# A change to a kernel

A Trainium2 kernel in Tile for eight cores. Each change is traced through the code before it is run; then its result is given, and at the end why.

## The inputs

From the reference program:

~~~python
kernel_name = 'mk_recurrent_d2_jaxref_r8_4f5700'
~~~

The reference program's inputs, by name, type and shape, before any split over the cores:

~~~text
L0_attn_x: bfloat16 [16, 256, 128]
L0_attn_Wq: bfloat16 [128, 512]
L0_attn_Wk: bfloat16 [128, 512]
L0_attn_Wv: bfloat16 [128, 128]
L0_attn_Wg: bfloat16 [128, 128]
L0_attn_Wgk1: bfloat16 [128, 16]
L0_attn_Wgk2: bfloat16 [16, 512]
L0_attn_bgk2: bfloat16 [512]
L0_attn_Wo: bfloat16 [128, 128]
L0_attn_gnw: bfloat16 [32]
L0_ffn_Wg: bfloat16 [8, 128]
L0_ffn_W1: bfloat16 [8, 512, 128]
L0_ffn_b1: bfloat16 [8, 512]
L0_ffn_Wo: bfloat16 [128, 256]
L0_ffn_bo: bfloat16 [128]
L1_attn_w_qkv: bfloat16 [128, 384]
L1_attn_w_proj: bfloat16 [128, 128]
L1_ffn_router_w: bfloat16 [16, 128]
L1_ffn_router_bias: bfloat16 [16]
L1_ffn_bank_mag: bfloat16 [16, 128, 256]
L1_ffn_bank_freq: bfloat16 [16, 128, 256]
L1_ffn_bank_phase: bfloat16 [16, 256]
L1_ffn_bank_down: bfloat16 [16, 256, 128]
L1_ffn_norm_w: bfloat16 [128]
~~~

## The kernel

This version passes the check below.

~~~python
from concourse import mybir
import concourse.bass as bass
F32 = mybir.dt.float32
BF = mybir.dt.bfloat16
U32 = mybir.dt.uint32
ACT = mybir.ActivationFunctionType
ALU = mybir.AluOpType
AX = mybir.AxisListType
def input_shard_spec():
    return {"L0_attn_x": (("core_a", "core_b", "hbm"), None, None)}
def bc(ap, axis, n):
    u = ap.unsqueeze(axis)
    shp = list(u.shape)
    shp[axis] = n
    return u.to_broadcast(shp)
def kernel(tc, ins, outs):
    nc = tc.nc
    out = outs[0]
    V, S, G, T = nc.vector, nc.scalar, nc.gpsimd, nc.tensor
    mm = T.matmul
    PI2 = 6.283185307179586
    MAGIC = 12582912.0
    F16 = mybir.dt.float16
    ENG = mybir.EngineType
    with (
        tc.sbuf_pool(name="const", bufs=1) as cp,
        tc.sbuf_pool(name="work", bufs=1) as wp,
        tc.sbuf_pool(name="roll", bufs=3) as rp,
        tc.psum_pool(name="ps", bufs=3) as pp,
        tc.psum_pool(name="pf", bufs=3) as pf,
        tc.psum_pool(name="pl", bufs=2) as pl,
    ):
        def ps(shape, dt=F32, name="ps"):
            return pp.tile(shape, dt, name=name, tag="A")
        def psf(shape, dt=F32, name="psf"):
            return pf.tile(shape, dt, name=name, tag="F")
        def psl(shape, dt=F32, name="psl"):
            return pl.tile(shape, dt, name=name, tag="L")
        x_sb = cp.tile([128, 4, 128], BF, name="x_sb")
        nc.sync.dma_start(out=x_sb[:], in_=ins["L0_attn_x"][:, :, :].rearrange("b (t p) d -> p (b t) d", p=128))
        wgk1 = cp.tile([128, 16], BF, name="wgk1")
        nc.scalar.dma_start(out=wgk1[:], in_=ins["L0_attn_Wgk1"][:, :])
        wgk2 = cp.tile([17, 512], BF, name="wgk2")
        nc.scalar.dma_start(out=wgk2[0:16, :], in_=ins["L0_attn_Wgk2"][:, :])
        nc.scalar.dma_start(out=wgk2[16:17, :], in_=ins["L0_attn_bgk2"][:].unsqueeze(0))
        gw = cp.tile([8, 128], BF, name="gw")
        nc.sync.dma_start(out=gw[:], in_=ins["L0_ffn_Wg"][:, :])
        w1t = wp.tile([128, 1, 4096], BF, name="w1t", tag="t8d")
        nc.sync.dma_start_transpose(out=w1t[:], in_=ins["L0_ffn_W1"][:, :, :].rearrange("e h d -> (e h) d"))
        stack = cp.tile([89, 128], BF, name="stack")
        nc.sync.dma_start(out=stack[0:8, :], in_=ins["L0_ffn_Wg"][:, :])
        nc.sync.dma_start(out=stack[57:89, :], in_=ins["L0_ffn_b1"][:, :].rearrange("e (c p) -> (e c) p", p=128))
        nc.sync.dma_start(out=stack[8:24, :], in_=ins["L1_ffn_router_w"][:, :])
        nc.sync.dma_start(out=stack[24:56, :], in_=ins["L1_ffn_bank_phase"][:, :].rearrange("n (c p) -> (n c) p", p=128))
        nc.sync.dma_start(
            out=stack[56:57, :].rearrange("o (r q) -> o r q", r=4),
            in_=bc(ins["L0_attn_gnw"][:].unsqueeze(0), 1, 4),
        )
        w1a = wp.tile([128, 8, 256], BF, name="w1a", tag="ev0")
        b1t = wp.tile([1, 8, 256], BF, name="b1t", tag="ev1")
        b1r = b1t[:]
        nc.sync.dma_start(out=b1r, in_=ins["L0_ffn_b1"][:, 0:256].unsqueeze(0))
        wq = cp.tile([128, 512], BF, name="wq")
        nc.scalar.dma_start(out=wq[:], in_=ins["L0_attn_Wq"][:, :])
        wk = cp.tile([128, 512], BF, name="wk")
        nc.scalar.dma_start(out=wk[:], in_=ins["L0_attn_Wk"][:, :])
        wvg = cp.tile([128, 256], BF, name="wvg")
        nc.sync.dma_start(out=wvg[:, 0:128], in_=ins["L0_attn_Wv"][:, :])
        nc.sync.dma_start(out=wvg[:, 128:256], in_=ins["L0_attn_Wg"][:, :])
        wot = cp.tile([128, 2, 128], BF, name="wot")
        nc.sync.dma_start_transpose(out=wot[:], in_=ins["L0_ffn_Wo"][:, :])
        wo_a = cp.tile([128, 128], BF, name="wo_a")
        nc.sync.dma_start(out=wo_a[:], in_=ins["L0_attn_Wo"][:, :])
        bo_bc = cp.tile([128, 128], BF, name="bo_bc")
        nc.sync.dma_start(out=bo_bc[:], in_=ins["L0_ffn_bo"][:].partition_broadcast(128))
        wqkv = cp.tile([128, 384], BF, name="wqkv")
        nc.sync.dma_start(out=wqkv[:], in_=ins["L1_attn_w_qkv"][:, :])
        wpr = cp.tile([128, 128], BF, name="wpr")
        nc.sync.dma_start(out=wpr[:], in_=ins["L1_attn_w_proj"][:, :])
        rb_bc = cp.tile([128, 16], BF, name="rb_bc")
        nc.sync.dma_start(out=rb_bc[:], in_=ins["L1_ffn_router_bias"][:].partition_broadcast(128))
        nw_bc = cp.tile([128, 128], BF, name="nw_bc")
        nc.sync.dma_start(out=nw_bc[:], in_=ins["L1_ffn_norm_w"][:].partition_broadcast(128))
        S.preload_act_table_set("softplus")
        idf = cp.tile([128, 128], F32, name="idf")
        G.memset(idf[:], 0.0)
        G.affine_select(out=idf[:], in_=idf[:], pattern=[[-1, 128]], compare_op=ALU.not_equal, fill=1.0, base=0, channel_multiplier=1)
        idb = cp.tile([128, 128], BF, name="idb")
        G.tensor_copy(idb[:], idf[:])
        mhalf = cp.tile([128, 16], F32, name="mhalf")
        G.memset(mhalf[:], -0.5)
        ones1 = cp.tile([1, 128], BF, name="ones1")
        G.memset(ones1[:], 1.0 / 128)
        cen = cp.tile([128, 128], BF, name="cen")
        V.tensor_scalar(out=cen[:], in0=idf[:], scalar1=-1.0 / 128, scalar2=None, op0=ALU.add)
        wm = cp.tile([128, 512], BF, name="wm")
        V.memset(wm[:], 1.0)
        lrT = wp.tile([17, 512], BF, name="lrT")
        G.memset(lrT[:], 1.0)
        def rsqrt_dve(x, yi, a):
            V.tensor_scalar(out=yi[:], in0=x[:].bitcast(mybir.dt.int32), scalar1=1, scalar2=None, op0=ALU.logical_shift_right)
            V.tensor_scalar(out=yi[:], in0=yi[:], scalar1=-1.0, scalar2=float(0x5F3759DF), op0=ALU.mult, op1=ALU.add)
            yf = yi[:].bitcast(F32)
            for _ in range(2):
                V.tensor_tensor(a[:], yf, yf, ALU.mult)
                V.scalar_tensor_tensor(out=a[:], in0=a[:], scalar=0.5, in1=x[:], op0=ALU.mult, op1=ALU.mult)
                V.scalar_tensor_tensor(out=yf, in0=a[:], scalar=1.5, in1=yf, op0=ALU.subtract, op1=ALU.mult)
            return yf
        def rsqrt_pool(dst, src, n, mul, add):
            G.tensor_scalar(out=dst, in0=src, scalar1=mul, scalar2=add, op0=ALU.mult, op1=ALU.add)
            G.tensor_tensor(dst, dst, mhalf[:, 0:n], ALU.pow)
        def layernorm(src, dst, tiles, name, mid=None):
            n = len(tiles)
            st = wp.tile([128, n, 6], F32, name=name + "st")
            mv = wp.tile([128, n, 2], F32, name=name + "mv")
            rs = wp.tile([128, n], F32, name=name + "rs")
            for i, t in enumerate(tiles):
                V.bn_stats(out=st[:, i, :], in_=src[:, t, :])
            for i in range(n):
                V.bn_aggr(out=mv[:, i, :], in_=st[:, i, :])
            rsqrt_pool(rs[:], mv[:, :, 1], n, 1.0, 1e-5)
            if mid:
                mid()
            for i, t in enumerate(tiles):
                V.tensor_scalar(out=dst[:, t, :], in0=src[:, t, :], scalar1=mv[:, i, 0:1], scalar2=rs[:, i : i + 1], op0=ALU.subtract, op1=ALU.mult)
        def top2(sc, nt, n, io, name):
            v8 = wp.tile([128, nt, 8], F32, name=name + "v8")
            i8 = wp.tile([128, nt, 8], U32, name=name + "i8")
            for t in range(nt):
                V.max(out=v8[:, t, :], in_=sc[:, t, :])
            for t in range(nt):
                V.max_index(out=i8[:, t, :], in_max=v8[:, t, :], in_values=sc[:, t, :])
            fi = wp.tile([128, nt, 2], F32, name=name + "fi")
            V.tensor_copy(fi[:], i8[:, :, 0:2])
            m = wp.tile([128, nt, n], F32, name=name + "m")
            o1 = wp.tile([128, nt, n], F32, name=name + "o1")
            iob = bc(io[:], 1, nt)
            V.tensor_tensor(o1[:], iob, fi[:, :, 0:1].to_broadcast([128, nt, n]), ALU.is_equal)
            V.tensor_tensor(m[:], iob, fi[:, :, 1:2].to_broadcast([128, nt, n]), ALU.is_equal)
            V.tensor_tensor(m[:], m[:], o1[:], ALU.add)
            return v8, m, o1
        ms = tc.manual_schedule(engines={ENG.PE})
        def warm(n, w=512):
            junk = ps([128, 512], F32, "junk")
            for _ in range(n):
                mm(junk[:, 0:w], lhsT=wm[:, 0:128], rhs=wm[:, 0:w], start=True, stop=True)
        ms.__enter__()
        xn = wp.tile([128, 4, 128], BF, name="xn")
        layernorm(x_sb, xn, range(4), "ln0")
        warm(9)
        xtp = ps([128, 512], BF, "xtp")
        for t in range(4):
            T.transpose(xtp[:, t * 128 : (t + 1) * 128], xn[:, t, :], idb[:])
        xnT = wp.tile([128, 512], BF, name="xnT")
        V.tensor_copy(xnT[:], xtp[:])
        cc = cp.tile([128, 128], BF, name="cc")
        G.memset(cc[:, 0:64], 1.0 / 16)
        G.memset(cc[:, 64:128], -1.0 / 16)
        G.affine_select(out=cc[:, 0:64], in_=cc[:, 0:64], pattern=[[-1, 64]], compare_op=ALU.is_gt, fill=0.0, base=0, channel_multiplier=1)
        G.affine_select(out=cc[:, 0:64], in_=cc[:, 0:64], pattern=[[0, 64]], compare_op=ALU.is_ge, fill=0.0, base=63, channel_multiplier=-1)
        G.affine_select(out=cc[:, 64:128], in_=cc[:, 64:128], pattern=[[1, 64]], compare_op=ALU.is_ge, fill=0.0, base=64, channel_multiplier=-1)
        G.affine_select(out=cc[:, 64:128], in_=cc[:, 64:128], pattern=[[0, 64]], compare_op=ALU.is_gt, fill=0.0, base=-63, channel_multiplier=1)
        cd = cp.tile([128, 2], BF, name="cd")
        G.memset(cd[:], -1.0 / 16)
        G.affine_select(out=cd[:, 0:1], in_=cd[:, 0:1], pattern=[[0, 1]], compare_op=ALU.is_gt, fill=0.0, base=-63, channel_multiplier=1)
        G.affine_select(out=cd[:, 1:2], in_=cd[:, 1:2], pattern=[[0, 1]], compare_op=ALU.is_ge, fill=0.0, base=63, channel_multiplier=-1)
        io8 = cp.tile([128, 8], F32, name="io8")
        G.iota(io8[:], pattern=[[1, 8]], base=0, channel_multiplier=0, allow_small_or_imprecise_dtypes=True)
        tri = cp.tile([128, 128], BF, name="tri")
        G.memset(tri[:], 1.0)
        G.affine_select(out=tri[:], in_=tri[:], pattern=[[1, 128]], compare_op=ALU.is_ge, fill=0.0, base=0, channel_multiplier=-1)
        utr = cp.tile([128, 128], BF, name="utr")
        G.memset(utr[:], 1.0)
        G.affine_select(out=utr[:], in_=utr[:], pattern=[[1, 128]], compare_op=ALU.is_gt, fill=0.0, base=0, channel_multiplier=-1)
        onesb = cp.tile([128, 128], BF, name="onesb")
        G.memset(onesb[:], 1.0)
        hm = cp.tile([128, 16], F32, name="hm")
        G.memset(hm[:], 1.0)
        G.affine_select(out=hm[:], in_=hm[:], pattern=[[-8, 16]], compare_op=ALU.is_ge, fill=0.0, base=0, channel_multiplier=1)
        G.affine_select(out=hm[:], in_=hm[:], pattern=[[8, 16]], compare_op=ALU.is_gt, fill=0.0, base=8, channel_multiplier=-1)
        hmb = cp.tile([128, 16], BF, name="hmb")
        G.tensor_copy(hmb[:], hm[:])
        io16 = cp.tile([128, 16], F32, name="io16")
        G.iota(io16[:], pattern=[[1, 16]], base=0, channel_multiplier=0, allow_small_or_imprecise_dtypes=True)
        iop = cp.tile([128, 1], F32, name="iop")
        G.iota(iop[:], pattern=[[0, 1]], base=0, channel_multiplier=1, allow_small_or_imprecise_dtypes=True)
        ior = cp.tile([128, 128, 16], BF, name="ior")
        G.iota(ior[:], pattern=[[1, 128], [0, 16]], base=0, channel_multiplier=0, allow_small_or_imprecise_dtypes=True)
        va = wp.tile([128, 4, 16, 9], BF, name="va")
        G.memset(va[:], 1.0)
        warm(2)
        lrp = ps([16, 512], F32, "lrp")
        mm(lrp[:], lhsT=wgk1[:], rhs=xnT[:], start=True, stop=True)
        S.activation(lrT[0:16, :], lrp[:], ACT.Copy)
        gtp = psf([128, 8], BF, "gtp")
        T.transpose(gtp[:], gw[:], idb[0:8, 0:8])
        gateT = cp.tile([128, 8], BF, name="gateT")
        V.tensor_copy(gateT[:], gtp[:])
        glp = psf([128, 4, 8], F32, "glp")
        for t in range(4):
            mm(glp[:, t, :], lhsT=xnT[:, t * 128 : (t + 1) * 128], rhs=gateT[:], start=True, stop=True)
        warm(2)
        sp = wp.tile([128, 4, 512], BF, name="sp")
        for t in range(4):
            zp = ps([128, 512], F32, "zp")
            mm(zp[:], lhsT=lrT[:, t * 128 : (t + 1) * 128], rhs=wgk2[:], start=True, stop=True)
            S.activation(sp[:, t, :], zp[:], ACT.Softplus, scale=-1.0)
        gl = wp.tile([128, 4, 8], F32, name="gl")
        V.tensor_copy(gl[:], glp[:])
        gv8, gm, _ = top2(gl, 4, 8, io8, "g")
        V.tensor_tensor(gl[:], gl[:], gv8[:, :, 0:1].to_broadcast([128, 4, 8]), ALU.subtract)
        S.activation(gl[:], gl[:], ACT.Exp)
        zs = wp.tile([128, 4], F32, name="zs")
        V.tensor_reduce(out=zs[:], in_=gl[:], axis=AX.X, op=ALU.add)
        V.tensor_tensor(gm[:], gm[:], gl[:], ALU.mult)
        s2 = wp.tile([128, 4], F32, name="s2")
        V.tensor_reduce(out=s2[:], in_=gm[:], axis=AX.X, op=ALU.add)
        den = wp.tile([128, 4], F32, name="den")
        V.scalar_tensor_tensor(out=den[:], in0=zs[:], scalar=1e-9, in1=s2[:], op0=ALU.mult, op1=ALU.add)
        V.reciprocal(den[:], den[:])
        csum = wp.tile([128, 4], F32, name="csum")
        V.tensor_tensor(csum[:], s2[:], den[:], ALU.mult)
        comb = wp.tile([128, 4, 8], F32, name="comb")
        V.scalar_tensor_tensor(out=comb[:], in0=gm[:], scalar=0.5, in1=bc(den[:], 2, 8), op0=ALU.mult, op1=ALU.mult)
        stT = cp.tile([128, 89], F32, name="stT")
        ph = cp.tile([128, 32], F32, name="ph")
        wo_s = cp.tile([128, 128], BF, name="wo_s")
        b1h = cp.tile([128, 32], F32, name="b1h")
        def small_weights():
            stp = ps([128, 89], BF, "stp")
            T.transpose(stp[:], stack[:], idb[0:89, 0:89])
            V.tensor_copy(stT[:], stp[:])
            V.tensor_scalar(out=ph[:], in0=stT[:, 24:56], scalar1=0.1 + PI2 / 4, scalar2=1.0 / PI2, op0=ALU.add, op1=ALU.mult)
            V.tensor_scalar(out=wo_s[:], in0=wo_a[:], scalar1=stT[:, 56:57], scalar2=0.5, op0=ALU.mult, op1=ALU.mult)
            V.tensor_scalar(out=b1h[:], in0=stT[:, 57:89], scalar1=0.5, scalar2=None, op0=ALU.mult)
        xnT1 = wp.tile([128, 512], BF, name="xnT1")
        V.tensor_scalar(out=xnT1[:], in0=xnT[:], scalar1=1.0, scalar2=None, op0=ALU.add)
        def fold(k):
            wv = w1t[:, 0, :].rearrange("p (e j) -> p e j", e=8)[:, 2 * k : 2 * k + 2, 0:256]
            wbp = psf([128, 2, 256], F32, "wbp")
            mm(wbp[:], lhsT=cen[:], rhs=wv, start=True, stop=False)
            mm(wbp[:], lhsT=ones1[:], rhs=b1r[:, 2 * k : 2 * k + 2, :], start=False, stop=True)
            S.activation(w1a[:, 2 * k : 2 * k + 2, :], wbp[:], ACT.Copy)
        cb = wp.tile([128, 4, 8, 128], BF, name="cb", tag="t8c")
        def combine_rows():
            cbp = ps([32, 128], F32, "cbp")
            T.transpose(cbp[:], comb[:].rearrange("p t e -> p (t e)"), idf[:])
            cbt = wp.tile([32, 128], BF, name="cbt")
            V.tensor_copy(cbt[:], cbp[:])
            cdr = nc.dram_tensor("comb_scratch", [32, 128], BF, kind="Internal")
            nc.sync.dma_start(out=cdr[:, :], in_=cbt[:])
            for t in range(4):
                nc.sync.dma_start(out=cb[:, t, :, :], in_=cdr[t * 8 : t * 8 + 8, :].partition_broadcast(128))
        dcp = ps([128, 8], F32, "dcp")
        for s in range(2):
            for h in range(4):
                o = dcp[:, s * 4 + h : s * 4 + h + 1]
                mm(o, lhsT=sp[:, 2 * s, h * 128 : (h + 1) * 128], rhs=cd[:, 0:1], start=True, stop=False)
                mm(o, lhsT=sp[:, 2 * s + 1, h * 128 : (h + 1) * 128], rhs=cd[:, 1:2], start=False, stop=True)
        dec = wp.tile([128, 8], F32, name="dec")
        S.activation(dec[:], dcp[:], ACT.Exp)
        gla_ = wp.tile([128, 4, 4, 512], BF, name="gla", tag="pt16")
        ep, em, qi, ki = (gla_[:, i] for i in range(4))
        ko = wp.tile([128, 4, 256], BF, name="ko")
        v_sb = wp.tile([128, 4, 128], BF, name="v_sb")
        sg = wp.tile([128, 4, 128], BF, name="sg")
        on = wp.tile([128, 4, 128], BF, name="on")
        oT = wp.tile([128, 512], BF, name="oT")
        s0 = wp.tile([128, 4, 128], F32, name="s0", tag="f2b")
        aT = {k: wp.tile([128, 8, 128], BF, name="aT" + k) for k in ("00", "01", "11")}
        def gla(s):
            cs = slice(s * 256, s * 256 + 256)
            ts = slice(2 * s, 2 * s + 2)
            for h in range(4):
                gq = ps([128, 2, 256], F32, "gq")
                for u in range(2):
                    mm(gq[:, 0, u * 128 : (u + 1) * 128], lhsT=sp[:, 2 * s + u, h * 128 : (h + 1) * 128], rhs=cc[:], start=True, stop=True)
                mm(gq[:, 1, :], lhsT=wq[:, h * 128 : (h + 1) * 128], rhs=xnT[:, cs], start=True, stop=True)
                S.activation(ep[:, h, cs], gq[:, 0, :], ACT.Exp)
                S.activation(em[:, h, cs], gq[:, 0, :], ACT.Exp, scale=-1.0)
                V.tensor_tensor(qi[:, h, cs], gq[:, 1, :], ep[:, h, cs], ALU.mult)
                kp = psf([128, 256], F32, "kp")
                mm(kp[:], lhsT=wk[:, h * 128 : (h + 1) * 128], rhs=xnT[:, cs], start=True, stop=True)
                V.tensor_tensor(ki[:, h, cs], kp[:], em[:, h, cs], ALU.mult)
                G.tensor_scalar(out=ko[:, h, s * 128 : (s + 1) * 128], in0=ki[:, h, s * 256 : s * 256 + 128], scalar1=dec[:, s * 4 + h : s * 4 + h + 1], scalar2=None, op0=ALU.mult)
                yield
            vgp = psf([128, 2, 256], F32, "vgp")
            for u in range(2):
                t = 2 * s + u
                mm(vgp[:, u, :], lhsT=xnT[:, t * 128 : (t + 1) * 128], rhs=wvg[:], start=True, stop=True)
            S.activation(v_sb[:, ts, :], vgp[:, :, 0:128], ACT.Copy)
            S.activation(sg[:, ts, :], vgp[:, :, 128:256], ACT.Tanh, scale=0.5)
            V.scalar_tensor_tensor(out=sg[:, ts, :], in0=sg[:, ts, :], scalar=1.0, in1=vgp[:, :, 128:256], op0=ALU.add, op1=ALU.mult)
            op = psl([128, 2, 128], F32, "op")
            yield
            b0 = slice(s * 256, s * 256 + 128)
            b1 = slice(s * 256 + 128, s * 256 + 256)
            for kind in ("00", "11", "01"):
                ap_ = ps([128, 4, 128], F32, "ap" + kind)
                for h in range(4):
                    l, r = {"00": (ki[:, h, b0], qi[:, h, b0]), "11": (ki[:, h, b1], qi[:, h, b1]), "01": (ko[:, h, s * 128 : (s + 1) * 128], qi[:, h, b1])}[kind]
                    mm(ap_[:, h, :], lhsT=l, rhs=r, start=True, stop=True)
                dst = aT[kind][:, s * 4 : s * 4 + 4, :]
                if kind == "00":
                    V.tensor_tensor(dst, ap_[:], bc(tri[:], 1, 4), ALU.mult)
                    continue
                S.activation(dst, ap_[:], ACT.Copy)
                if kind == "11":
                    G.affine_select(out=dst, in_=dst, pattern=[[0, 4], [1, 128]], compare_op=ALU.is_ge, fill=0.0, base=0, channel_multiplier=-1)
            yield
            for h in range(4):
                i = s * 4 + h
                hc = slice(h * 32, (h + 1) * 32)
                mm(op[:, 0, hc], lhsT=aT["00"][:, i, :], rhs=v_sb[:, 2 * s, hc], start=True, stop=True)
                mm(op[:, 1, hc], lhsT=aT["01"][:, i, :], rhs=v_sb[:, 2 * s, hc], start=True, stop=False)
                mm(op[:, 1, hc], lhsT=aT["11"][:, i, :], rhs=v_sb[:, 2 * s + 1, hc], start=False, stop=True)
            op8 = op[:].rearrange("p t (h v) -> p (t h) v", v=32)
            osq = rp.tile([128, 8, 32], F32, name="osq", tag="fs", bufs=2)
            S.activation(osq[:], op8, ACT.Square)
            oss = rp.tile([128, 8], F32, name="oss", bufs=2)
            V.tensor_reduce(out=oss[:], in_=osq[:], axis=AX.X, op=ALU.add)
            ors = rp.tile([128, 8], F32, name="ors", bufs=2)
            V.tensor_scalar(out=oss[:], in0=oss[:], scalar1=1.0 / 32, scalar2=1e-5 * 128.0, op0=ALU.mult, op1=ALU.add)
            oyi = rp.tile([128, 8], mybir.dt.int32, name="oyi", bufs=2)
            ors = rsqrt_dve(oss, oyi, ors)
            V.tensor_tensor(on[:, ts, :].rearrange("p t (h v) -> p (t h) v", v=32), op8, bc(ors, 2, 32), ALU.mult)
            V.tensor_tensor(on[:, ts, :], on[:, ts, :], sg[:, ts, :], ALU.mult)
            yield
            otp = psf([128, 256], BF, "otp")
            for u in range(2):
                T.transpose(otp[:, u * 128 : (u + 1) * 128], on[:, 2 * s + u, :], idb[:])
            S.activation(oT[:, cs], otp[:], ACT.Copy)
            yield
            s0p = psf([128, 2, 128], F32, "s0p")
            for u in range(2):
                mm(s0p[:, u, :], lhsT=oT[:, cs][:, u * 128 : (u + 1) * 128], rhs=wo_s[:], start=True, stop=True)
            S.activation(s0[:, ts, :], s0p[:], ACT.Copy)
            yield
        f0l = {}
        def ffn(s):
            cs = slice(s * 256, s * 256 + 256)
            f0l[s] = psl([128, 2, 128], F32, "f0p")
            ths, ggs = {}, {}
            def gate_half(e):
                bp = psf([128, 2, 256], F32, "bp")
                ths[e] = rp.tile([128, 2, 256], BF, name="th", tag="tm", bufs=8)
                for c in range(2):
                    i = e * 4 + 2 + c
                    mm(bp[:, c, :], lhsT=w1t[:, 0, i * 128 : (i + 1) * 128], rhs=xnT[:, cs], start=True, stop=True)
                for c in range(2):
                    i = e * 4 + 2 + c
                    S.activation(ths[e][:, c, :], bp[:, c, :], ACT.Tanh, scale=0.5, bias=b1h[:, i : i + 1])
            xcs = {}
            def scaled(e):
                xcs[e] = rp.tile([128, 2, 128], BF, name="xc")
                G.tensor_tensor(xcs[e][:], xnT1[:, cs].rearrange("p (t n) -> p t n", t=2), cb[:, 2 * s : 2 * s + 2, e, :], ALU.mult)
            def linear_half(e):
                xc = xcs.pop(e)
                ap_ = ps([128, 2, 256], F32, "ap")
                for c in range(2):
                    mm(ap_[:, c, :], lhsT=w1a[:, e, c * 128 : (c + 1) * 128], rhs=xc[:].rearrange("p t n -> p (t n)"), start=True, stop=True)
                ggs[e] = rp.tile([128, 2, 256], BF, name="gg")
                V.scalar_tensor_tensor(out=ggs[e][:], in0=ths.pop(e)[:], scalar=1.0, in1=ap_[:], op0=ALU.add, op1=ALU.mult)
            def down0(e):
                gg = ggs.pop(e)
                for c in range(2):
                    for u in range(2):
                        mm(f0l[s][:, u, :], lhsT=gg[:, c, u * 128 : (u + 1) * 128], rhs=wot[:, c, :], start=(e == 0 and c == 0 and u == 0), stop=(e == 7 and c == 1), skip_group_check=True)
            for e in range(10):
                if e < 8:
                    scaled(e)
                    gate_half(e)
                if 1 <= e < 9:
                    linear_half(e - 1)
                if e >= 2:
                    down0(e - 2)
                yield
        x1 = wp.tile([128, 4, 128], F32, name="x1")
        x1p = wp.tile([128, 4, 128], F32, name="x1p")
        xdr = nc.dram_tensor("x1_scratch", [512, 128], F32, kind="Internal")
        rdr = nc.dram_tensor("rank_scratch", [16, 512], BF, kind="Internal")
        xm = wp.tile([128, 4, 128], F32, name="xm")
        xmb = wp.tile([128, 4, 128], BF, name="xmb")
        xmT = wp.tile([128, 512], BF, name="xmT")
        qT2 = wp.tile([128, 512], BF, name="qT2")
        kT2 = wp.tile([128, 512], BF, name="kT2")
        rmb = wp.tile([128, 4, 16], BF, name="rmb")
        rk = wp.tile([128, 4, 16], BF, name="rk")
        rkf = wp.tile([128, 4, 16], F32, name="rkf")
        rkc = wp.tile([128, 4, 16], F32, name="rkc")
        wtb = wp.tile([128, 4, 16], BF, name="wtb")
        rT = wp.tile([16, 512], BF, name="rT")
        rbc = wp.tile([128, 16, 512], BF, name="rbc", tag="t16")
        P = wp.tile([128, 4, 128, 16], BF, name="P")
        pT = wp.tile([128, 16, 512], BF, name="pT", tag="pt16")
        def kmv(h):
            V.tensor_scalar(out=km[:, h, 256:512], in0=kT2[:, 256:512], scalar1=hm[:, h : h + 1], scalar2=None, op0=ALU.mult)
        def l1a(s):
            cs = slice(s * 256, s * 256 + 256)
            ts = slice(2 * s, 2 * s + 2)
            f0p = f0l[s]
            f0 = rp.tile([128, 2, 128], F32, name="f0", tag="fs", bufs=2)
            t0 = rp.tile([128, 2, 128], F32, name="t0", tag="yv", bufs=2)
            for u in range(2):
                V.scalar_tensor_tensor(out=f0[:, u, :], in0=bo_bc[:], scalar=csum[:, 2 * s + u : 2 * s + u + 1], in1=f0p[:, u, :], op0=ALU.mult, op1=ALU.add)
            yield
            S.activation(t0[:], f0[:], ACT.Tanh, scale=0.5)
            yield
            V.tensor_tensor(f0[:], f0[:], s0[:, ts, :], ALU.mult)
            V.scalar_tensor_tensor(out=t0[:], in0=t0[:], scalar=1.0, in1=f0[:], op0=ALU.add, op1=ALU.mult)
            V.scalar_tensor_tensor(out=x1[:, ts, :], in0=t0[:], scalar=0.5, in1=x_sb[:, ts, :], op0=ALU.mult, op1=ALU.add)
            st = wp.tile([128, 2, 6], F32, name=f"ln1st{s}")
            mv = wp.tile([128, 2, 2], F32, name=f"ln1mv{s}")
            rs = wp.tile([128, 2], F32, name=f"ln1rs{s}")
            for u in range(2):
                V.bn_stats(out=st[:, u, :], in_=x1[:, 2 * s + u, :])
            for u in range(2):
                V.bn_aggr(out=mv[:, u, :], in_=st[:, u, :])
            yield
            rsqrt_pool(rs[:], mv[:, :, 1], 2, 1.0, 1e-5)
            yield
            for u in range(2):
                t = 2 * s + u
                V.tensor_scalar(out=xm[:, t, :], in0=x1[:, t, :], scalar1=mv[:, u, 0:1], scalar2=rs[:, u : u + 1], op0=ALU.subtract, op1=ALU.mult)
            yield
            xmp = ps([128, 256], F32, "xmp")
            for u in range(2):
                T.transpose(xmp[:, u * 128 : (u + 1) * 128], xm[:, 2 * s + u, :], idf[:])
            yield
            xmT32 = rp.tile([128, 256], F32, name="xmT32", tag="yv", bufs=2)
            V.tensor_copy(xmT32[:], xmp[:])
            S.activation(xmT[:, cs], xmp[:], ACT.Copy)
            yield
            rlp = ps([128, 2, 16], F32, "rlp")
            for u in range(2):
                mm(rlp[:, u, :], lhsT=xmT32[:, u * 128 : (u + 1) * 128], rhs=stT[:, 8:24], start=True, stop=True)
            qkp = ps([128, 2, 256], F32, "qkp")
            mm(qkp[:, 1, :], lhsT=wqkv[:, 128:256], rhs=xmT[:, cs], start=True, stop=True)
            mm(qkp[:, 0, :], lhsT=wqkv[:, 0:128], rhs=xmT[:, cs], start=True, stop=True)
            yield
            G.tensor_copy(xmb[:, ts, :], xm[:, ts, :])
            S.activation(kT2[:, cs], qkp[:, 1, :], ACT.Copy)
            S.activation(qT2[:, cs], qkp[:, 0, :], ACT.Copy)
            vp = ps([128, 2, 128], F32, "vp")
            for u in range(2):
                mm(vp[:, u, :], lhsT=xmT[:, cs][:, u * 128 : (u + 1) * 128], rhs=wqkv[:, 256:384], start=True, stop=True)
            S.activation(va[:, ts, :, 0:8], vp[:].rearrange("p t (h d) -> p t h d", d=8), ACT.Copy)
            for h in range(6 if s else 0, 16):
                nc.sync.dma_start(out=km[8 * h : 8 * h + 8, h, cs], in_=kT2[8 * h : 8 * h + 8, cs])
            if s:
                for h in range(4, 6):
                    S.activation(km[:, h, cs], kT2[:, cs], ACT.Copy, scale=hm[:, h : h + 1])
            rl = rp.tile([128, 2, 16], F32, name="rl", bufs=2)
            V.tensor_tensor(rl[:], rlp[:], bc(rb_bc[:], 1, 2), ALU.add)
            rv8, rm, ro1 = top2(rl, 2, 16, io16, f"r{s}")
            V.tensor_copy(rmb[:, ts, :], rm[:])
            yield
            rkp = ps([128, 2, 16], F32, "rkp")
            for u in range(2):
                t = 2 * s + u
                for t2 in range(t):
                    mm(rkp[:, u, :], lhsT=onesb[:], rhs=rmb[:, t2, :], start=(t2 == 0), stop=False)
                mm(rkp[:, u, :], lhsT=utr[:], rhs=rmb[:, t, :], start=(t == 0), stop=True)
            yield
            V.scalar_tensor_tensor(out=rkf[:, ts, :], in0=rkp[:], scalar=1.0, in1=rm[:], op0=ALU.add, op1=ALU.mult)
            V.tensor_scalar(out=rkf[:, ts, :], in0=rkf[:, ts, :], scalar1=-1.0, scalar2=None, op0=ALU.add)
            V.tensor_scalar(out=rkc[:, ts, :], in0=rkf[:, ts, :], scalar1=200.0, scalar2=None, op0=ALU.min)
            V.tensor_copy(rk[:, ts, :], rkc[:, ts, :])
            yield
            rtp = ps([16, 256], F32, "rtp")
            for u in range(2):
                T.transpose(rtp[:, u * 128 : (u + 1) * 128], rkc[:, 2 * s + u, :], idf[:])
            yield
            S.activation(rT[:, cs], rtp[:], ACT.Copy)
            nc.sync.dma_start(out=rdr[:, cs], in_=rT[:, cs])
            for qd in range(2):
                nc.sync.dma_start(out=rbc[:, qd * 8 : qd * 8 + 8, cs], in_=rdr[qd * 8 : qd * 8 + 8, cs].partition_broadcast(128))
            yield
            nc.sync.dma_start(out=xdr[cs, :].rearrange("(t p) d -> p t d", p=128), in_=x1[:, ts, :])
            nc.sync.dma_start(out=x1p[64 * s : 64 * s + 64, :, :], in_=xdr[cs, :].rearrange("(p t) d -> p t d", t=4))
            rr = rp.tile([128, 2], F32, name="rr", bufs=2)
            V.tensor_tensor(rr[:], rv8[:, :, 1], rv8[:, :, 0], ALU.subtract)
            S.activation(rr[:], rr[:], ACT.Exp)
            rw1 = rp.tile([128, 2], F32, name="rw1", bufs=2)
            V.tensor_scalar(out=rw1[:], in0=rr[:], scalar1=1.0, scalar2=None, op0=ALU.add)
            V.reciprocal(rw1[:], rw1[:])
            V.tensor_tensor(rr[:], rr[:], rw1[:], ALU.mult)
            V.tensor_tensor(rw1[:], rw1[:], rr[:], ALU.subtract)
            V.tensor_tensor(rm[:], rm[:], bc(rr[:], 2, 16), ALU.mult)
            V.tensor_tensor(ro1[:], ro1[:], bc(rw1[:], 2, 16), ALU.mult)
            V.tensor_tensor(wtb[:, ts, :], rm[:], ro1[:], ALU.add)
            yield
        def onehot(t, h=None):
            r = slice(0, 128) if h is None else slice(64 * h, 64 * h + 64)
            V.tensor_tensor(P[:, t, r, :], ior[:, r, :], bc(rk[:, t, :], 1, 128 if h is None else 64), ALU.is_equal)
        def slots(s, q):
            cs = slice(s * 256, s * 256 + 256)
            V.tensor_scalar(out=pT[:, q * 8 : q * 8 + 8, cs], in0=rbc[:, q * 8 : q * 8 + 8, cs], scalar1=iop[:], scalar2=None, op0=ALU.is_equal)
        y = wp.tile([128, 4, 128], BF, name="y")
        def attention(s):
            oap = psl([128, 2, 16, 9], F32, "oap")
            pts = {}
            def av(h):
                pt = pts.pop(h)
                mm(oap[:, 0, h, :], lhsT=pt[:, 0:128], rhs=va[:, 2 * s, h, :], start=True, stop=True)
                mm(oap[:, 1, h, :], lhsT=pt[:, 128:256], rhs=va[:, 2 * s, h, :], start=True, stop=False)
                mm(oap[:, 1, h, :], lhsT=pt[:, 256:384], rhs=va[:, 2 * s + 1, h, :], start=False, stop=True)
            c0 = s * 256
            for h in range(16):
                scp = psf([128, 384], F32, "scp")
                mm(scp[:, 0:256], lhsT=km[:, h, c0 : c0 + 128], rhs=qT2[:, c0 : c0 + 256], start=True, stop=True)
                mm(scp[:, 256:384], lhsT=km[:, h, c0 + 128 : c0 + 256], rhs=qT2[:, c0 + 128 : c0 + 256], start=True, stop=True)
                pt = rp.tile([128, 384], BF, name="pt", bufs=6)
                S.activation(pt[:], scp[:], ACT.Exp, scale=8.0 ** -0.5)
                dgv = pt[:].rearrange("p (b f) -> p b f", b=3)[:, 0:3:2, :]
                G.affine_select(out=dgv, in_=dgv, pattern=[[0, 2], [1, 128]], compare_op=ALU.is_ge, fill=0.0, base=0, channel_multiplier=-1)
                pts[h] = pt
                if h >= 3:
                    av(h - 3)
                yield
            for h in range(13, 16):
                av(h)
            rc = rp.tile([128, 2, 16], F32, name="rc", bufs=1)
            V.reciprocal(rc[:], oap[:, :, :, 8])
            V.tensor_tensor(y[:, 2 * s : 2 * s + 2, :].rearrange("p b (h d) -> p b h d", d=8), oap[:, :, :, 0:8], bc(rc[:], 3, 8), ALU.mult)
            yield
        def run(g, n=100):
            for _ in range(n):
                if next(g, 0) == 0:
                    return
        xgoe = wp.tile([128, 2, 16, 128], BF, name="xgoe", tag="t8d")
        xg, oe = xgoe[:, 0], xgoe[:, 1]
        xps = {}
        def xgpart(q, t):
            if t == 0:
                xps[q] = ps([128, 512], F32, "xp")
            mm(xps[q][:], lhsT=xmb[:, t, :], rhs=P[:, t, q * 32 : q * 32 + 32, :].rearrange("p r e -> p (r e)"), start=(t == 0), stop=(t == 3))
            if t == 3:
                V.tensor_copy(xg[:, :, q * 32 : q * 32 + 32].rearrange("p e r -> p r e"), xps.pop(q)[:].rearrange("p (r e) -> p r e", e=16))
        def xgather(q):
            for t in range(4):
                xgpart(q, t)
        g0, g1, u0, u1 = gla(0), gla(1), ffn(0), ffn(1)
        warm(3)
        run(g0, 2)
        combine_rows()
        bmag = cp.tile([128, 16, 256], BF, name="bmag")
        bfrq = cp.tile([128, 16, 256], BF, name="bfrq")
        bdn = cp.tile([128, 16, 2, 128], BF, name="bdn")
        for hf in range(2):
            e = slice(hf * 8, hf * 8 + 8)
            nc.sync.dma_start(out=bfrq[:, e, :], in_=ins["L1_ffn_bank_freq"][e, :, :].rearrange("n d h -> d n h"))
        for hf in range(2):
            e = slice(hf * 8, hf * 8 + 8)
            nc.sync.dma_start(out=bmag[:, e, :], in_=ins["L1_ffn_bank_mag"][e, :, :].rearrange("n d h -> d n h"))
        for hf in range(2):
            e = slice(hf * 8, hf * 8 + 8)
            nc.sync.dma_start(out=bdn[:, e, :, :], in_=ins["L1_ffn_bank_down"][e, :, :].rearrange("n (c p) d -> p n c d", p=128))
        run(g0, 2)
        small_weights()
        run(g0, 1)
        run(g1, 1)
        run(g0, 1)
        run(g1, 1)
        run(g0, 1)
        run(g1, 3)
        fold(0)
        fold(1)
        run(g1, 1)
        fold(2)
        fold(3)
        run(g0)
        run(g1, 1)
        km = wp.tile([128, 16, 512], BF, name="km")
        for h in range(16):
            G.memset(km[:, h, :], 0.0)
        ws = wp.tile([128, 16], F32, name="ws")
        def slotw(wsp):
            for t in range(4):
                for e in range(16):
                    mm(wsp[:, e : e + 1], lhsT=P[:, t, :, e], rhs=wtb[:, t, e : e + 1], start=(t == 0 and e == 0), stop=(t == 3), skip_group_check=True)
                    if t == 3 and e == 15:
                        V.tensor_copy(ws[:], wsp[:])
                    if e % 4 == 3:
                        yield
        def attw(u, n):
            for _ in range(n):
                warm(1, 384)
                run(u, 1)
        def ffnw(u, n):
            for _ in range(n):
                run(u, 1)
        ffnw(u0, 6)
        run(g1, 1)
        ffnw(u0, 1)
        run(g1)
        ffnw(u0, 2)
        ffnw(u1, 1)
        run(u0)
        ms.__exit__(None, None, None)
        ms = tc.manual_schedule(engines={ENG.PE, ENG.DVE, ENG.Activation, ENG.SP, ENG.Pool})
        ms.__enter__()
        l0, l1 = l1a(0), l1a(1)
        att0, att1 = attention(0), attention(1)
        def step(*gens):
            for g in gens:
                run(g, 1)
        step(u1, l0, u1, l0, l0, u1, u1, l0, u1, l0, l0, u1, l0, l0, u1, l0, u1, l0, l0, u1, l0)
        run(u1)
        onehot(0, 0)
        step(l0, l1, att0, l1, att0, l1, l1, att0, att0, att0, att0, att0)
        onehot(0, 1)
        step(l1, l1, att0, l1)
        onehot(1, 0)
        step(l1, att0, l1, att0, att0)
        kmv(0)
        kmv(1)
        step(l1, att0)
        onehot(1, 1)
        step(l1)
        xgpart(0, 0)
        run(att0, 1)
        xgpart(0, 1)
        xgpart(1, 0)
        step(l1, att0, l1)
        onehot(2)
        kmv(2)
        kmv(3)
        xgpart(1, 1)
        run(att0)
        onehot(3)
        run(att1, 2)
        for q in range(2):
            for t in range(2, 4):
                xgpart(q, t)
                run(att1, 1)
        run(l0)
        for t in range(4):
            xgpart(2, t)
            run(att1, 1)
        slots(0, 0)
        slots(0, 1)
        for t in range(4):
            xgpart(3, t)
            run(att1, 1)
        run(l1)
        slots(1, 0)
        slots(1, 1)
        run(att1)
        wsp = psl([128, 16], F32, "wsp")
        sw = slotw(wsp)
        sqk = rp.tile([128, 2, 512], BF, name="sqk", tag="fs", bufs=2)
        def squares():
            for j, z in enumerate((qT2, kT2)):
                G.tensor_tensor(sqk[:, j, :], z[:], z[:], ALU.mult)
        flag = wp.tile([1, 1], mybir.dt.int32, name="flag")
        def makeflag():
            nqp = ps([128, 9, 16], F32, "nqp")
            for j in range(2):
                for t in range(4):
                    mm(nqp[:, j * 4 + t, :], lhsT=sqk[:, j, t * 128 : (t + 1) * 128], rhs=hmb[:], start=True, stop=True)
            for t in range(4):
                mm(nqp[0:16, 8, 0:1], lhsT=rmb[:, t, :], rhs=onesb[:, 0:1], start=(t == 0), stop=(t == 3))
            yield
            nmx = wp.tile([128, 1], F32, name="nmx")
            vio = wp.tile([128, 2], BF, name="vio")
            V.tensor_reduce(out=nmx[:], in_=nqp[:, 0:8, :].rearrange("p a b -> p (a b)"), axis=AX.X, op=ALU.max)
            V.tensor_scalar(out=vio[0:16, 1:2], in0=nqp[0:16, 8, 0:1], scalar1=128.5, scalar2=None, op0=ALU.is_gt)
            V.tensor_scalar(out=vio[:, 0:1], in0=nmx[:], scalar1=160.0, scalar2=None, op0=ALU.is_gt)
            yield
            flp = ps([1, 1], F32, "flp")
            mm(flp[:], lhsT=vio[:, 0:1], rhs=onesb[:, 0:1], start=True, stop=False)
            mm(flp[:], lhsT=vio[0:16, 1:2], rhs=onesb[0:16, 0:1], start=False, stop=True)
            yield
            V.tensor_copy(flag[:], flp[:])
            yield
        def slow():
            sc = 8.0 ** -0.5
            for s in range(2):
                for b in range(2):
                    t = 2 * s + b
                    n = 128 * (b + 1)
                    c0 = s * 256
                    yp = psf([128, 16, 8], F32, "yp")
                    zr = rp.tile([128, 16], F32, name="zr", bufs=1)
                    for h in range(16):
                        qs = ps([128, 256], F32, "qs")
                        mm(qs[:, 0:n], lhsT=qT2[:, t * 128 : (t + 1) * 128], rhs=km[:, h, c0 : c0 + n], start=True, stop=True)
                        sm = rp.tile([128, 512], F32, name="sm", tag="fs", bufs=2)[:, 0:n]
                        V.tensor_copy(sm, qs[:, 0:n])
                        G.affine_select(out=sm[:, n - 128 : n], in_=sm[:, n - 128 : n], pattern=[[-1, 128]], compare_op=ALU.is_ge, fill=-3.0e38, base=0, channel_multiplier=1)
                        mx = rp.tile([128, 1], F32, name="mx", bufs=2)
                        V.tensor_reduce(out=mx[:], in_=sm, axis=AX.X, op=ALU.max)
                        V.tensor_scalar(out=sm, in0=sm, scalar1=mx[:], scalar2=-1.0e6, op0=ALU.subtract, op1=ALU.max)
                        pq = rp.tile([128, 256], BF, name="pq", bufs=2)
                        S.activation(pq[:, 0:n], sm, ACT.Exp, scale=sc, accum_out=zr[:, h : h + 1])
                        for b2 in range(b + 1):
                            ptp = ps([128, 128], BF, "ptp")
                            T.transpose(ptp[:], pq[:, b2 * 128 : (b2 + 1) * 128], idb[:])
                            ptt = rp.tile([128, 128], BF, name="ptt", bufs=2)
                            V.tensor_copy(ptt[:], ptp[:])
                            mm(yp[:, h, :], lhsT=ptt[:], rhs=va[:, 2 * s + b2, h, 0:8], start=(b2 == 0), stop=(b2 == b))
                    V.reciprocal(zr[:], zr[:])
                    V.tensor_tensor(y[:, t, :].rearrange("p (h d) -> p h d", d=8), yp[:], bc(zr[:], 2, 8), ALU.mult)
            run(proj())
            for r in range(1, 4):
                V.tensor_scalar(out=rkc[:], in0=rkf[:], scalar1=-128.0 * r, scalar2=-1.0, op0=ALU.add, op1=ALU.max)
                V.tensor_scalar(out=rk[:], in0=rkc[:], scalar1=200.0, scalar2=None, op0=ALU.min)
                for t in range(4):
                    onehot(t)
                for q in range(4):
                    xgather(q)
                run(slotw(ps([128, 16], F32, "wsp")))
                for e in range(16):
                    tpp = ps([128, 4, 128], BF, "tpp")
                    for t in range(4):
                        T.transpose(tpp[:, t, :], P[:, t, :, e], idb[:])
                    V.tensor_copy(pT[:, e, :], tpp[:].rearrange("p t n -> p (t n)"))
                for g in range(8):
                    fpart(g)
                for g in range(8):
                    mag(g)
                    cs = rp.tile([128, 512], BF, name="cs", tag="cs")
                    sin(g, cs)
                    hidden(g, cs)
                    combine(g, False)
        r_sb = wp.tile([128, 4096], F32, name="r_sb", tag="t16")
        hid = wp.tile([128, 16, 2, 128], BF, name="hid", tag="t8c")
        f1p = psl([128, 4, 128], F32, "f1p")
        def experts(g, w, ap):
            for e2 in range(2):
                e = g * 2 + e2
                for c in range(2):
                    mm(ap[:, (e2 * 2 + c) * 128 : (e2 * 2 + c + 1) * 128], lhsT=w[:, e, c * 128 : (c + 1) * 128], rhs=xg[:, e, :], start=True, stop=True)
        def rsl(g):
            return r_sb[:, g * 512 : g * 512 + 256].bitcast(F16)
        def fpart(g, on_act=False):
            fp_ = ps([128, 512], F32, "fp")
            experts(g, bfrq, fp_)
            fs = r_sb[:, g * 512 : (g + 1) * 512]
            S.activation(fs, fp_[:], ACT.Softplus)
            yv = rp.tile([128, 4, 128], F16, name="yv", tag="yh")
            if on_act:
                for n in range(4):
                    S.activation(yv[:, n, :], fs[:, n * 128 : (n + 1) * 128], ACT.Identity, scale=1.0 / PI2, bias=ph[:, g * 4 + n : g * 4 + n + 1])
            else:
                V.scalar_tensor_tensor(out=yv[:], in0=fs.rearrange("p (n f) -> p n f", n=4), scalar=1.0 / PI2, in1=bc(ph[:, g * 4 : g * 4 + 4], 2, 128), op0=ALU.mult, op1=ALU.add)
            kr = rp.tile([128, 4, 128], F16, name="kr", bufs=2)
            V.tensor_scalar(out=kr[:], in0=yv[:], scalar1=MAGIC, scalar2=MAGIC, op0=ALU.add, op1=ALU.subtract)
            V.tensor_tensor(rsl(g).rearrange("p (n f) -> p n f", n=4), yv[:], kr[:], ALU.subtract)
        tms = {}
        def mag(g):
            mp_ = psf([128, 512], F32, "mp")
            experts(g, bmag, mp_)
            tms[g] = rp.tile([128, 512], BF, name="tm", tag="tm", bufs=8)
            S.activation(tms[g][:], mp_[:], ACT.Tanh)
        def sin(g, cs):
            S.activation(cs[:], rsl(g), ACT.Sin, scale=6.2831845)
        def hidden(g, cs):
            hidden1(g, cs)
            hidden2(g)
        def hidden1(g, cs):
            hv = hid[:, g * 2 : g * 2 + 2, :, :]
            V.tensor_tensor(hv.rearrange("p n c f -> p (n c f)"), tms[g][:], cs[:], ALU.mult)
        def hidden2(g):
            dp = ps([128, 2, 128], F32, "dp")
            for e2 in range(2):
                e = g * 2 + e2
                for c in range(2):
                    mm(dp[:, e2, :], lhsT=hid[:, e, c, :], rhs=bdn[:, e, c, :], start=(c == 0), stop=(c == 1))
            V.tensor_tensor(oe[:, g * 2 : g * 2 + 2, :], dp[:], bc(ws[:, g * 2 : g * 2 + 2], 2, 128), ALU.mult)
        def combine(g, first):
            for e2 in range(2):
                e = g * 2 + e2
                for t in range(4):
                    mm(f1p[:, t, :], lhsT=pT[:, e, t : 512 : 4], rhs=oe[:, e, :], start=(first and e == 0 and t == 0), stop=(e == 15), skip_group_check=True)
        s1p = psl([128, 4, 128], F32, "s1p")
        def proj():
            ytp = ps([128, 512], BF, "ytp")
            for t in range(4):
                T.transpose(ytp[:, t * 128 : (t + 1) * 128], y[:, t, :], idb[:])
            yT = rp.tile([128, 512], BF, name="yT", bufs=1)
            S.activation(yT[:], ytp[:], ACT.Copy)
            yield
            for t in range(4):
                mm(s1p[:, t, :], lhsT=yT[:, t : 512 : 4], rhs=wpr[:], start=True, stop=True)
            yield
        ms.__exit__(None, None, None)
        with tc.manual_schedule(engines={ENG.PE, ENG.DVE, ENG.Activation, ENG.SP, ENG.Pool}):
            squares()
            for g in range(8):
                fpart(g)
                run(sw, 1)
            S.preload_act_table_set("silu_and_others")
            for g in range(8):
                mag(g)
                run(sw, 1)
            mf, pj = makeflag(), proj()
            run(mf, 1)
            for g in range(10):
                if g < 8:
                    cs = rp.tile([128, 512], BF, name="cs", tag="cs")
                    sin(g, cs)
                    hidden1(g, cs)
                run(mf, 1)
                if g == 7:
                    run(pj, 1)
                if 1 <= g < 9:
                    hidden2(g - 1)
                if g >= 2:
                    combine(g - 2, True)
                if g == 8:
                    run(pj, 1)
        fv = nc.values_load(flag[0:1, 0:1], min_val=0, max_val=64)
        fss = wp.tile([128, 4], F32, name="fss")
        fsq = wp.tile([128, 4, 128], BF, name="fsq")
        f1 = wp.tile([128, 4, 128], F32, name="f1", tag="f2b")
        sl = wp.tile([128, 4, 128], F32, name="sl")
        xo = wp.tile([128, 2, 2, 128], BF, name="xo")
        yi = wp.tile([128, 4], mybir.dt.int32, name="yi")
        ya = wp.tile([128, 4], F32, name="ya")
        def tail():
            for t in range(4):
                S.activation(fsq[:, t, :], f1p[:, t, :], ACT.Square, accum_out=fss[:, t : t + 1])
            V.tensor_tensor(f1[:], f1p[:], bc(nw_bc[:], 1, 4), ALU.mult)
            V.tensor_scalar(out=fss[:], in0=fss[:], scalar1=1.0 / 128, scalar2=1e-6, op0=ALU.mult, op1=ALU.add)
            fr = rsqrt_dve(fss, yi, ya)
            for hf in range(2):
                ts = slice(2 * hf, 2 * hf + 2)
                for t in (2 * hf, 2 * hf + 1):
                    S.activation(sl[:, t, :], f1[:, t, :], ACT.Silu, scale=fr[:, t : t + 1])
                V.tensor_tensor(sl[:, ts, :], sl[:, ts, :], s1p[:, ts, :], ALU.mult)
                V.tensor_tensor(xo[:, hf, :, :], sl[:, ts, :], x1p[:, ts, :], ALU.add)
        with tc.If(fv > 0, preferred_fallthrough_block=False) as cmp:
            slow()
            tail()
        with cmp.Else():
            tail()
        ev = [wp.tile([128, 8, 256], BF, name=f"ev{hf}", tag=f"ev{hf}") for hf in range(2)]
        ov = out[:, :, :].rearrange("(r b) t d -> r (b t d)", r=8).rearrange("r (p h f) -> p h r f", p=128, h=2)
        with tc.collective(replica_groups=[list(range(8))], shared_outs=[ev[0][:], ev[1][:]], sems=2) as ccx:
            for hf in range(2):
                ccx.remote_dma_broadcast_einops(ev[hf][:], xo[:, hf, :, :].rearrange("p t d -> p (t d)"), remote_sem=ccx.sems[hf], repeat="R p f -> S p R f")
            for hf in range(2):
                ccx.wait_inc(ccx.sems[hf], 16, acquire=[ev[hf][:]])
        for hf in range(2):
            nc.sync.dma_start(out=ov[:, hf, :, :], in_=ev[hf][:])
~~~

## The check

Each version is built for the chip and then run in the instruction-level simulator with its race detector on. The run must end, and the outputs must be finite and agree with the reference within bounds. A version can fail by a data race, a semaphore race, a deadlock, NaN or inf, wrong values, a read of memory that it has not written, or a refusal by the build. The simulator fills memory that was never written with NaN and refuses most reads of bytes that still belong to an earlier tile. Tile gives a tile its slot at its first write; tiles of one tag take their slots in the order in which the code first writes them, while other ready work may be reordered; a deadlock over slots is found when the kernel is built.

## Change 1, to the kernel above

~~~diff
--- before.py
+++ after.py
@@ -597,32 +597,34 @@
         ffnw(u0, 2)
         ffnw(u1, 1)
         run(u0)
+        def step(*gens):
+            for g in gens:
+                run(g, 1)
+        l0, l1 = l1a(0), l1a(1)
+        att0, att1 = attention(0), attention(1)
+        step(l0, l0, l0, l0, l0)
+        ffnw(u1, 6)
+        step(l0, l0, u1, l0, l0, u1, l0, l0, l0, l0)
+        step(u1)
+        run(u1)
         ms.__exit__(None, None, None)
         ms = tc.manual_schedule(engines={ENG.PE, ENG.DVE, ENG.Activation, ENG.SP, ENG.Pool})
         ms.__enter__()
-        l0, l1 = l1a(0), l1a(1)
-        att0, att1 = attention(0), attention(1)
-        def step(*gens):
-            for g in gens:
-                run(g, 1)
-        step(u1, l0, u1, l0, l0, u1, u1, l0, u1, l0, l0, u1, l0, l0, u1, l0, u1, l0, l0, u1, l0)
-        run(u1)
+        step(l1, l1, att0, l1, l1, att0, att0, att0, att0, att0)
         onehot(0, 0)
-        step(l0, l1, att0, l1, att0, l1, l1, att0, att0, att0, att0, att0)
+        step(l1, l1, att0, l1)
         onehot(0, 1)
-        step(l1, l1, att0, l1)
-        onehot(1, 0)
         step(l1, att0, l1, att0, att0)
         kmv(0)
         kmv(1)
         step(l1, att0)
-        onehot(1, 1)
         step(l1)
         xgpart(0, 0)
         run(att0, 1)
         xgpart(0, 1)
         xgpart(1, 0)
         step(l1, att0, l1)
+        onehot(1)
         onehot(2)
         kmv(2)
         kmv(3)
~~~

### Trace

1. Hunk lines in order.
   - The `step`, `l0, l1`, `att0, att1` definitions move above the first `ms.__exit__`. The whole of `u1` and 13 pieces of `l0` now run while only PE is manually scheduled. Touched, among others: PSUM tags A, F, L; roll tags `fs`, `yv`, `tm`, `gg`, `xc`, `rl`; `km`, `rbc`, `rdr`.
   - A new list of `l1`/`att0` steps opens the all-engine region.
   - `onehot(0, 0)` and `onehot(0, 1)` sit later relative to `l0`.
   - `onehot(1, 0)` and `onehot(1, 1)` are removed. One `onehot(1)` appears after `step(l1, att0, l1)` and writes `P[:, 1, 0:128, :]`.

2. Do the generators advance far enough? `l1a` has 14 yields. `l0` gets 5 steps, then 8 in the mixed list, so 13. Piece 11 writes `rk[:, 0:2, :]`, piece 13 loads `rbc`, and `run(l0)` later takes piece 14. `ffn` has 10 yields: `u1` has 1 from before, then 6, 2 and 1, which makes 10, and `run(u1)` exhausts it. All of `f0l[1]` is therefore issued before `l1` piece 1 reads it. These counts close.

3. Are `km` and `kmv` still ordered? `l0` piece 9 fills `kT2[:, 0:256]` and sends `km` rows by DMA, before the first `att0` step. `l1` takes 4 pieces, then 3, then 2: after `step(l1, att0, l1, att0, att0)` it stands at 9, the piece that writes `kT2[:, 256:512]`. `kmv(0)` comes directly afterwards, so its source is written.

4. Can the slots lock? Tag L has 2 buffers, and the order is `op`, `op`, `f0p`, `f0p`, `oap`. The first `oap` takes the slot of `f0l[0]`, whose last reader is `l0` piece 1, long before. The second `oap` follows `l1` piece 1, the last reader of `f0l[1]`. Tag A has 3 buffers: from piece 6 on the order is `xmp`, `ap`, `rlp`, `qkp`, `vp`, `ap`. `vp` can take the slot of `ap`, read by the DVE `scalar_tensor_tensor` of `linear_half(6)`, which needs no later PE work. The next `ap` can take the slot of `rlp`, and the `rl` add that reads it needs no later PE work. No cycle shows.

5. Do the roll tiles hold? `f0` takes an `fs` slot after the two `osq` tiles, whose reduces belong to the finished `gla` generators. `t0` and `xmT32` are the two `yv` tiles of `l0`; `l1` reuses them only after `l0` pieces 3 and 8 have issued their reads. These uses are unaffected by the move.

6. Who writes `P` before each `xgpart`? `P` is a `wp` tile under its own name, with shape [128, 4, 128, 16]. Its only writer is `onehot`: `V.tensor_tensor(P[:, t, r, :], ...)`. The order after the change is:
   - `onehot(0, 0)` writes `P[:, 0, 0:64, :]`.
   - `onehot(0, 1)` writes `P[:, 0, 64:128, :]`.
   - `kmv(0)`, `kmv(1)`, then `step(l1, att0)` and `step(l1)`; none of them writes `P`.
   - `xgpart(0, 0)` reads `P[:, 0, 0:32, :]`, which is written.
   - `run(att0, 1)`.
   - `xgpart(0, 1)`: here t = 1, q = 0, and the rhs is `P[:, t, q * 32 : q * 32 + 32, :]`, which is `P[:, 1, 0:32, :]`.
   - `xgpart(1, 0)` reads `P[:, 0, 32:64, :]`, which is written.
   - `step(l1, att0, l1)`, and only then `onehot(1)`.

7. Could `onehot(1)` still run before that matmul? Dependencies come from access history in code order, so the read in `xgpart(0, 1)` precedes the write in `onehot(1)`. The later write has to wait for the read. PE and DVE are both manually scheduled here, so neither is reordered. Before the change both halves of `onehot(1, ...)` stood above `xgpart(0, 0)`; `step` on `l1` and `att0` supplies no substitute write.

8. What would the matmul stream? Partitions 0 to 127 of `P[:, 1, 0:32, :]`, 512 BF16 elements each, are bytes nothing has written. They are NaN in the simulator, and they would enter `xps[0]` and then `xg`. `xgpart(1, 1)` follows `onehot(1)` and is fine, so the fault is the one read at q = 0, t = 1.

9. Forecast: pool order, counts and `km` hold. The read of unwritten `P[:, 1, 0:32, :]` in `xgpart(0, 1)` is certain on every schedule and comes before any NaN could reach an output. The expected first failure is a read of memory that was never written.

Verdict before the run: it reads memory that it has not written, or goes out of bounds (chance of passing: 2 in 100).

### Result

The version read memory that it had not written, or went out of bounds.

~~~text
concourse.bass_interp.WorkerFailure: Worker process crashed during simulation: 1 (exit code 1), 2 (exit code 1), 3 (exit code 1), 4 (exit code 1), 5 (exit code 1), 6 (exit code 1), 7 (exit code 1), 8 (exit code 1)
Worker 1 raised RuntimeError: Attempt to read data for sbuf tensor P_357 (id: 92) accessed memory that's uninitialized
(The other workers' errors are in this exception's `raised`, and on stderr.)
~~~

## Trying a fix

Step 6 of the trace found this fault: `xgpart(0, 1)` streams `P[:, 1, 0:32, :]` before the moved `onehot(1)`. The message reports an uninitialized SBUF read in tensor `P_357`, which matches `P`. A repair must write block 1 before that matmul; the merged call can simply move up.

~~~diff
--- before.py
+++ after.py
@@ -622,8 +622,8 @@
         xgpart(0, 0)
         run(att0, 1)
+        onehot(1)
         xgpart(0, 1)
         xgpart(1, 0)
         step(l1, att0, l1)
-        onehot(1)
         onehot(2)
         kmv(2)
~~~

The merged `onehot(1)` now precedes every read of `P[:, 1, ...]`, and its source `rk[:, 1, :]` comes from piece 11 of `l0`, issued earlier. The later blocks keep their order: `l1` stands at 13 before `onehot(2)`, so `rk[:, 2:4, :]` is written. No tile or slot is added. The remaining risk is a race or wrong value in the moved `u1` and `l0` work that the early stop hid; the counts show none. Chance of passing: 90 in 100.

The patched version passed the check.

The run confirms that `onehot(1)` above `xgpart(0, 1)` cures the unwritten read, and that no race or wrong value was hidden behind it in the simulated run; the patched version was not run on a chip. One call moves up past three lines, with no added wait beyond the write that the matmul needs. The merged `onehot(1)` and the moved `u1` and `l0` pieces all stay.

## Why change 1 failed

The check's rule decides the case: a matmul's read of SBUF bytes that were never written is refused. Tile takes its dependencies from code order, so a write that stands below a read cannot supply it. In the kernel before the change, `onehot(1, 0)` alone protected this read, since it wrote `P[:, 1, 0:64, :]`.

A chip would be harmed too (not run): by the code, the matmul would add products of `xmb` with leftover bytes to `xps[0]`, and so to `xg`, for slots 0 to 31.

The trace in hindsight. The forecast was right, and for the real cause. Steps 6 and 7 decided it, and both hold. One detail of step 1 is false and does not bear on the verdict: `onehot(0, 1)` follows 13 pieces of `l0` both before and after the change, so only `onehot(0, 0)`, which followed 12, sits later relative to `l0`. The failing run already showed that the build found no slot deadlock, since the program reached simulation. It left races and values elsewhere open; the pass of the patched version, which differs only in the place of `onehot(1)`, bears out the trace's counts for slots, generators and `km`.

To carry over. When a change moves or merges calls that fill a tile slice by slice, list each slice's writer and first reader in code order; here `xgpart(0, 1)` needed slots 0 to 31 of `P[:, 1]` before the merged `onehot(1)`.
